# A change to a kernel

A Trainium2 kernel in Tile for eight cores. Each change is traced through the code before it is run; then its result is given, and at the end why.

## The inputs

From the reference program:

~~~python
kernel_name = 'mk_seq_preln_d1_jaxref_r4_9157f5'
~~~

The reference program's inputs, by name, type and shape, before any split over the cores:

~~~text
L0_attn_hidden_states: bfloat16 [2, 1024, 512]
L0_attn_residual: bfloat16 [2, 512, 512]
L0_attn_W_in: bfloat16 [512, 2368]
L0_attn_conv_w: bfloat16 [1280, 4]
L0_attn_conv_b: bfloat16 [1280]
L0_attn_A_log: bfloat16 [64]
L0_attn_D: bfloat16 [64]
L0_attn_dt_bias: bfloat16 [64]
L0_attn_norm_w: bfloat16 [1024]
L0_attn_W_out: bfloat16 [1024, 512]
L0_attn_mup_vector: bfloat16 [2368]
L0_ffn_gate_w: bfloat16 [1408, 512]
L0_ffn_up_w: bfloat16 [1408, 512]
L0_ffn_down_w: bfloat16 [512, 1408]
L0_ffn_gate_s: bfloat16 [1408]
L0_ffn_up_s: bfloat16 [1408]
L0_ffn_down_s: bfloat16 [512]
~~~

## The kernel

This version passes the check below. Lines that stand in the diff are not repeated here, as marked.

~~~python
from concourse import mybir, bass
from contextlib import ExitStack
from concourse.libnrt import (
    TRN2_NUM_CORES_PER_NODE as NODE,
    PhysicalAddress,
    get_dma_mask_from_physical,
    logical_to_physical_core_id,
)
ACT = mybir.ActivationFunctionType
ALU = mybir.AluOpType
BF = mybir.dt.bfloat16
F32 = mybir.dt.float32
H = 64
NCH = 10
GROUPS = [list(range(8))]
def input_shard_spec():
    return {}
def pick(mask, n, taken=0):
    free = [e for e in range(16) if mask >> e & 1 and not taken >> e & 1][:n]
    assert len(free) == n, (hex(mask), hex(taken), n)
    return sum(1 << e for e in free)
def transfer(arm, rank, engines, taken, sem, src, dst):
    phys = logical_to_physical_core_id(arm.logical - arm.logical % 8 + rank, arm.node_id_4 & 1, trn_type="TRN2")
    mask = pick(get_dma_mask_from_physical(arm.pa.phys, phys), engines, taken)
    pa = PhysicalAddress.from_phys(phys)
    return mask, bass.RemoteDMATransfer(
        dma_engine_mask=mask, srcs=[src], dsts=[bass.Dst(dst, rid=pa.rid, pnc=pa.pnc, write_sem=sem)],
        alu_op=bass.HOSTGEN_ALU_COPY)
def pair(w2, n=8):
    q, h, _ = w2.shape
    return w2.unsqueeze(2).to_broadcast([q, h, n, 2])
def heads(x):
    return x.rearrange("q (h t two) -> q h t two", h=H, two=2)
def kernel(tc, ins, outs):
    nc = tc.nc
    V, S, G, T, Y = nc.vector, nc.scalar, nc.gpsimd, nc.tensor, nc.sync
    hs = ins["L0_attn_hidden_states"][:, :, :].rearrange("b l c -> (b l) c")
    W_in = ins["L0_attn_W_in"]
    conv_w, conv_b = ins["L0_attn_conv_w"], ins["L0_attn_conv_b"]
    mup = ins["L0_attn_mup_vector"]
    out = outs[0][:, :, :].rearrange("b l c -> (b l) c")
    pid = nc.partition_id()
    with ExitStack() as es:
        cp = es.enter_context(tc.sbuf_pool(name="const", bufs=1))
# ... lines 45 to 106 stand in the diff
                        pattern=[[-1, 128]], channel_multiplier=1)
        G.affine_select(out=LE[:], in_=ones[:], compare_op=ALU.is_ge, fill=0.0, base=0,
                        pattern=[[1, 128]], channel_multiplier=-1)
        SM = cp.tile([128, 128], BF, name="SM")
        CM = cp.tile([128, 128], BF, name="CM")
        H0 = cp.tile([128, 128], BF, name="H0")
# ... lines 113 to 154 stand in the diff
            V.tensor_scalar(xo, xin, mv[:n, 0:1], rs[:n], ALU.subtract, ALU.mult)
        xn = wp.tile([128, 2, 512], BF, name="xn", tag="xn")
        xnh = wp.tile([3, 512], BF, name="xnh")
        for i in range(2):
            layernorm(xt[:, i, :], 128, xn[:, i, :])
        layernorm(xh[:], 3, xnh[:], valid[0:3, 0:1])
        xnT = wp.tile([128, 4, 259], BF, name="xnT")
        for i in range(2):
            p = small((128, 4, 128), BF)
            for k in range(4):
                T.transpose(p[:, k, :], xn[:, i, k * 128:(k + 1) * 128], ident[:])
            S.copy(xnT[:, :, 3 + i * 128:3 + (i + 1) * 128], p[:])
# ... lines 167 to 186 stand in the diff
        S.activation(u1[:], u1[:], ACT.Exp, scale=-1.0)
        S.activation(u1[:], u1[:], ACT.Ln, bias=1.0)
        V.scalar_tensor_tensor(dt[:], v[:], 0.0, u1[:], ALU.max, ALU.add)
        V.scalar_tensor_tensor(af[:], dt[:], -1.0, aneg[:].unsqueeze(1).to_broadcast([128, 2, 64]),
# ... lines 191 to 196 stand in the diff
            for n, (m, i) in enumerate(terms):
                T.matmul(o, m[:], af[:, i, :], start=(n == 0), stop=(n == len(terms) - 1))
        expo(pw1[:, 0, :], (SM, 0))
        expo(pw1[:, 1, :], (SL, 0))
        expo(pw1[:, 2, :], (SL, 0), (H0, 1))
        expo(pw1[:, 3, :], (SL, 0), (ones, 1))
        expo(pw1[:, 4, :], (SM, 1))
        expo(pw1[:, 5, :], (SL, 1))
        expo(pw1[:, 6, :], (CM, 0))
        expo(pw1[:, 7, :], (CM, 1))
        expo(pw2[:, 0, :], (LE, 0))
        expo(pw2[:, 1, :], (ones, 0), (LE, 1))
        expo(pw2[:, 2, :], (ones, 0), (ones, 1))
        ew = wp.tile([128, 6, 64, 2], BF, name="ew")
        ee = wp.tile([128, 2, 64], F32, name="ee")
        ef = wp.tile([128, 2, 64], F32, name="ef")
        pay = wp.tile([128, 1152], BF, name="pay")
        S.activation(ew[:], pw1[:, 0:6, :].unsqueeze(3).to_broadcast([128, 6, 64, 2]), ACT.Exp)
        S.activation(ee[:], pw1[:, 6:8, :], ACT.Exp)
# ... lines 216 to 229 stand in the diff
            for k in range(4):
                T.matmul(p[:], win[:, k, 1024 + j * 128:1024 + (j + 1) * 128], xnT[:, k, :],
                         start=(k == 0), stop=(k == 3))
            if n % 2:
# ... lines 234 to 249 stand in the diff
                for j in range(hlf * 4, hlf * 4 + 4):
# ... lines 251 to 265 stand in the diff
        p = big()
        for hlf in range(2):
# ... lines 268 to 274 stand in the diff
                r = arm.logical % 8
                taken, tr = 0, []
                for d, n in ((1, 5), (2, 5), (3, 6)):
                    m, t = transfer(arm, r - r % 4 + (r + d) % 4, n, taken, cc.sems[0].sem, pay[:], every[:, d - 1, :])
                    taken |= m
# ... lines 280 to 285 stand in the diff
        gsc = wp.tile([128, 384], BF, name="gsc")
        V.tensor_copy(gsc[:], g00[:])
        gm = wp.tile([128, 2, 64], BF, name="gm")
        for i in range(2):
            b0 = 0 if i == 0 else 256
# ... lines 291 to 320 stand in the diff
                sl = slice(hlf * 512, (hlf + 1) * 512)
                if i == 0:
                    T.matmul(yi[64:128, sl], gsc[0:64, 64:128], xw[(0, 1)][0:64, sl], start=True, stop=True)
                else:
                    T.matmul(yi[0:64, sl], gsc[:, 128:192], xw[(0, 2)][:, sl], start=True, stop=True)
# ... lines 326 to 359 stand in the diff
        V.tensor_scalar(coef[:, 0, :], e1, valid[:, 1:2], None, ALU.mult)
        V.scalar_tensor_tensor(coef[:, 1, :], e1, valid[:, 2:3], e2, ALU.mult, ALU.mult)
        sin = wp.tile([128, 3, 1024], BF, name="sin")
        V.tensor_scalar(sin[:, 0, :], every[:, 0, 0:1024], valid[:, 0:1], None, ALU.mult)
        for d in (1, 2):
# ... lines 365 to 395 stand in the diff
                T.matmul(po[:], gt[:, j, ti], wo[:, j, :], start=(j == 0), stop=(j == 7))
            junk = wp.tile([128, 128], BF, name="junk", tag="junk", bufs=2)
# ... lines 398 to 426 stand in the diff
                V.tensor_tensor(fin[:, i, :], p[:], x2[:, i, :], ALU.add)
                for arm in tc.SwitchCoreId([mybir.EngineType.Pool], n=4 * NODE):
                    r = arm.logical % 8
                    m, t = transfer(arm, 0, 16 if r < 4 else 8, 0, cc.sems[i].sem, fin[:, i, :], fall[:, i, r, :])
# ... lines 431 to 436 stand in the diff
~~~

## The check

Each version is built for the chip and then run in the instruction-level simulator with its race detector on. The run must end, and the outputs must be finite and agree with the reference within bounds. A version can fail by a data race, a semaphore race, a deadlock, NaN or inf, wrong values, a read of memory that it has not written, or a refusal by the build. The simulator fills memory that was never written with NaN and refuses most reads of bytes that still belong to an earlier tile. Tile gives a tile its slot at its first write; tiles of one tag take their slots in the order in which the code first writes them, while other ready work may be reordered; a deadlock over slots is found when the kernel is built.

## Change 1, to the kernel above

~~~diff
--- before.py
+++ after.py
@@ -45,62 +45,53 @@
         wp = es.enter_context(tc.sbuf_pool(name="work", bufs=1))
         ps = es.enter_context(tc.psum_pool(name="ps", bufs=4))
         pb = es.enter_context(tc.psum_pool(name="pb", bufs=2))
-        es.enter_context(tc.manual_schedule(engines={mybir.EngineType.Activation}))
+        es.enter_context(tc.manual_schedule(engines={mybir.EngineType.Activation, mybir.EngineType.SP}))
         def small(shape=(128, 512), dtype=F32):
             return ps.tile(list(shape), dtype, name="small", tag="small")
         def big():
             return pb.tile([128, 1024], F32, name="big", tag="big")
         xt = wp.tile([128, 2, 512], BF, name="xt")
         xh = wp.tile([3, 512], BF, name="xh")
-        for i in range(2):
-            Y.dma_start(out=xt[:, i, :], in_=hs[bass.ds(pid * 256 + i * 128, 128), :])
-        Y.dma_start(out=xh[:], in_=hs[bass.ds((pid + 7) % 8 * 256 + 253, 3), :])
+        S.dma_start(out=xt[:], in_=hs[bass.ds(pid * 256, 256), :].rearrange("(i p) c -> p i c", i=2))
+        S.dma_start(out=xh[:], in_=hs[bass.ds((pid + 7) % 8 * 256 + 253, 3), :])
+        rows = cp.tile([28, 128], BF, name="rows")
+        cwr = cp.tile([10, 512], BF, name="cwr")
+        Y.dma_start(out=cwr[:], in_=conv_w[:, :].rearrange("(j c) k -> j (c k)", c=128))
+        Y.dma_start(out=rows[0:18, :], in_=mup[0:2304].rearrange("(r c) -> r c", c=128))
+        Y.dma_start(out=rows[18:28, :], in_=conv_b[:].rearrange("(r c) -> r c", c=128))
         win = cp.tile([128, 4, 2368], BF, name="win")
         wv = W_in[:, :].rearrange("(k p) c -> p k c", p=128)
         Y.dma_start(out=win[:, :, 2048:2368], in_=wv[:, :, 2048:2368])
-        Y.dma_start(out=win[:, :, 1024:1536], in_=wv[:, :, 1024:1536])
-        Y.dma_start(out=win[:, :, 1536:2048], in_=wv[:, :, 1536:2048])
-        Y.dma_start(out=win[:, :, 0:1024], in_=wv[:, :, 0:1024])
-        NR = 54
-        rows = cp.tile([NR, 128], BF, name="rows")
-        r0 = 0
-        idx = {}
-        for nm, src, lo, n in (
-            ("mz", mup, 0, 8), ("mx", mup, 1024, 10), ("cb", conv_b, 1024, 2),
-            ("nw", ins["L0_attn_norm_w"], 0, 8), ("gs", ins["L0_ffn_gate_s"], 0, 11),
-            ("us", ins["L0_ffn_up_s"], 0, 11), ("ds", ins["L0_ffn_down_s"], 0, 4),
-        ):
-            S.dma_start(out=rows[r0:r0 + n, :],
-                        in_=src[lo:lo + n * 128].rearrange("(r c) -> r c", c=128))
-            idx[nm] = r0
-            r0 += n
-        cwr = cp.tile([10, 512], BF, name="cwr")
-        S.dma_start(out=cwr[:], in_=conv_w[:, :].rearrange("(j c) k -> j (c k)", c=128))
-        cbrow = cp.tile([1, 1024], BF, name="cbrow")
-        S.dma_start(out=cbrow[:], in_=conv_b[0:1024].unsqueeze(0))
         dtp = cp.tile([128, 4, 64], BF, name="dtp")
         S.dma_start(out=dtp[:, 0, :], in_=mup[2304:2368].partition_broadcast(128))
         S.dma_start(out=dtp[:, 1, :], in_=ins["L0_attn_dt_bias"][:].partition_broadcast(128))
         S.dma_start(out=dtp[:, 2, :], in_=ins["L0_attn_A_log"][:].partition_broadcast(128))
-        S.dma_start(out=dtp[:, 3, :], in_=ins["L0_attn_D"][:].partition_broadcast(128))
-        dsb = cp.tile([128, 512], BF, name="dsb")
-        S.dma_start(out=dsb[:], in_=ins["L0_ffn_down_s"][:].partition_broadcast(128))
+        S.preload_act_table_set("natural_log_exp_and_others")
+        Y.dma_start(out=win[:, :, 1024:1536], in_=wv[:, :, 1024:1536])
+        Y.dma_start(out=win[:, :, 1536:2048], in_=wv[:, :, 1536:2048])
+        Y.dma_start(out=win[:, :, 0:1024], in_=wv[:, :, 0:1024])
         gT = cp.tile([128, 4, 1408], BF, name="gT")
         uT = cp.tile([128, 4, 1408], BF, name="uT")
-        dT = cp.tile([128, 11, 512], BF, name="dT")
         wo = cp.tile([128, 8, 512], BF, name="wo")
+        dwn = cp.tile([128, 4, 1408], BF, name="dwn")
         gw, uw, dw = ins["L0_ffn_gate_w"], ins["L0_ffn_up_w"], ins["L0_ffn_down_w"]
         for k in range(4):
             Y.dma_start_transpose(out=gT[:, k, :], in_=gw[:, k * 128:(k + 1) * 128])
-            Y.dma_start_transpose(out=uT[:, k, :], in_=uw[:, k * 128:(k + 1) * 128])
-        for k in range(11):
-            Y.dma_start_transpose(out=dT[:, k, :], in_=dw[:, k * 128:(k + 1) * 128])
         Y.dma_start(out=wo[:], in_=ins["L0_attn_W_out"][:, :].rearrange("(k p) c -> p k c", p=128))
+        Y.dma_start(out=dwn[:], in_=dw[:, :].rearrange("(k p) c -> p k c", p=128))
         ident = cp.tile([128, 128], BF, name="ident")
         ones = cp.tile([128, 128], BF, name="ones")
         G.memset(ones[:], 1.0)
         G.affine_select(out=ident[:], in_=ones[:], compare_op=ALU.is_equal, fill=0.0, base=0,
                         pattern=[[-1, 128]], channel_multiplier=1)
+        vtab = cp.tile([128, 3, 8], F32, name="vtab")
+        G.memset(vtab[:], 1.0)
+        for d in (1, 2, 3):
+            G.memset(vtab[:, d - 1, :].rearrange("q (b c) -> q b c", b=2)[:, :, 0:d], 0.0)
+        mhalf = cp.tile([128, 1], F32, name="mhalf")
+        G.memset(mhalf[:], -0.5)
+        valid = cp.tile([128, 3], F32, name="valid")
+        V.tensor_copy(valid[:].unsqueeze(2), vtab[:, :, bass.ds(pid, 1)])
         SL = cp.tile([128, 128], BF, name="SL")
         LE = cp.tile([128, 128], BF, name="LE")
         G.affine_select(out=SL[:], in_=ones[:], compare_op=ALU.is_gt, fill=0.0, base=0,
@@ -113,42 +104,32 @@
         TM = cp.tile([128, 64], BF, name="TM")
         G.tensor_copy(SM[:], SL[:])
         G.memset(SM[64:128, 0:64], 0.0)
+        G.tensor_copy(TM[0:64, :], LE[0:64, 0:64])
+        G.tensor_copy(TM[64:128, :], LE[64:128, 64:128])
         G.tensor_copy(CM[:], LE[:])
         G.memset(CM[0:64, 64:128], 0.0)
         G.memset(H0[0:64, :], 1.0)
         G.memset(H0[64:128, :], 0.0)
-        G.tensor_copy(TM[0:64, :], LE[0:64, 0:64])
-        G.tensor_copy(TM[64:128, :], LE[64:128, 64:128])
-        vtab = cp.tile([128, 3, 8], F32, name="vtab")
-        G.memset(vtab[:], 1.0)
-        for d in (1, 2, 3):
-            for c in range(8):
-                if c % 4 < d:
-                    G.memset(vtab[:, d - 1, c:c + 1], 0.0)
-        valid = cp.tile([128, 3], F32, name="valid")
-        V.tensor_copy(valid[:].unsqueeze(2), vtab[:, :, bass.ds(pid, 1)])
-        mhalf = cp.tile([128, 1], F32, name="mhalf")
-        G.memset(mhalf[:], -0.5)
-        pt = small((128, 64), BF)
-        T.transpose(pt[:, 0:NR], rows[:], ident[0:NR, 0:NR])
-        prm = cp.tile([128, NR], F32, name="prm")
-        V.tensor_copy(prm[:], pt[:, 0:NR])
+        yib = [wp.tile([128, 1024], BF, name=f"yib{i}") for i in range(2)]
+        G.memset(yib[0][0:64, :], 0.0)
         pc = small((128, 40), BF)
         for k in range(4):
             T.transpose(pc[:, k * 10:(k + 1) * 10],
                         cwr[:].rearrange("j (c k) -> j k c", k=4)[:, k, :], ident[0:10, 0:10])
+        pt = small((128, 28), BF)
+        T.transpose(pt[:], rows[:], ident[0:28, 0:28])
+        prm = cp.tile([128, 28], F32, name="prm")
+        V.tensor_copy(prm[:], pt[:])
         cwm = cp.tile([128, 4, 10], F32, name="cwm")
         V.tensor_tensor(cwm[:], pc[:].rearrange("q (k j) -> q k j", k=4),
-                        prm[:, idx["mx"]:idx["mx"] + 10].unsqueeze(1).to_broadcast([128, 4, 10]), ALU.mult)
-        def col(nm, j):
-            return prm[:, idx[nm] + j:idx[nm] + j + 1]
+                        prm[:, 8:18].unsqueeze(1).to_broadcast([128, 4, 10]), ALU.mult)
         def layernorm(xin, n, xo, scale_extra=None):
             st = wp.tile([128, 6], F32, name="st", tag="st", bufs=4)
             mv = wp.tile([128, 2], F32, name="mv", tag="mv", bufs=4)
             rs = wp.tile([128, 1], F32, name="rs", tag="rs", bufs=4)
             V.bn_stats(st[:n], xin)
             V.bn_aggr(mv[:n], st[:n])
-            G.tensor_scalar(rs[:n], mv[:n, 1:2], 1e-5, None, ALU.add)
+            V.tensor_scalar(rs[:n], mv[:n, 1:2], 1e-5, None, ALU.add)
             G.tensor_tensor(rs[:n], rs[:n], mhalf[:n], ALU.pow)
             if scale_extra is not None:
                 G.tensor_tensor(rs[:n], rs[:n], scale_extra, ALU.mult)
@@ -167,20 +148,20 @@
         p = small((128, 4, 4), BF)
         for k in range(4):
             T.transpose(p[:, k, 0:3], xnh[:, k * 128:(k + 1) * 128], ident[0:3, 0:3])
-        S.copy(xnT[:, :, 0:3], p[:, :, 0:3])
+        V.tensor_copy(xnT[:, :, 0:3], p[:, :, 0:3])
         pd = small((128, 2, 64))
         for i in range(2):
             for k in range(4):
                 T.matmul(pd[:, i, :], xnT[:, k, 3 + i * 128:3 + (i + 1) * 128], win[:, k, 2304:2368],
                          start=(k == 0), stop=(k == 3))
         aneg = cp.tile([128, 64], F32, name="aneg")
-        S.activation(aneg[:], dtp[:, 2, :], ACT.Exp)
         v = wp.tile([128, 2, 64], F32, name="v")
         u1 = wp.tile([128, 2, 64], F32, name="u1")
         dt = wp.tile([128, 2, 64], F32, name="dt")
         dt2 = wp.tile([128, 2, 64, 2], BF, name="dt2")
         a2 = wp.tile([128, 2, 64, 2], BF, name="a2")
         af = wp.tile([128, 2, 64], BF, name="af")
+        S.activation(aneg[:], dtp[:, 2, :], ACT.Exp)
         V.tensor_tensor(v[:], pd[:], dtp[:, 0, :].unsqueeze(1).to_broadcast([128, 2, 64]), ALU.mult)
         V.tensor_tensor(v[:], v[:], dtp[:, 1, :].unsqueeze(1).to_broadcast([128, 2, 64]), ALU.add)
         S.activation(u1[:], v[:], ACT.Abs)
@@ -191,6 +172,13 @@
                                ALU.mult, ALU.mult)
         V.tensor_copy(a2[:], af[:].unsqueeze(3).to_broadcast([128, 2, 64, 2]))
         V.tensor_copy(dt2[:], dt[:].unsqueeze(3).to_broadcast([128, 2, 64, 2]))
+        am = []
+        for i, eng in ((0, V), (1, G)):
+            t = wp.tile([128, 64, 64], BF, name="am", tag="am", bufs=2)
+            eng.tensor_tensor(t[:].rearrange("q h (t two) -> q h t two", two=2), pair(a2[:, i], 32),
+                              TM[:].rearrange("q (t two) -> q t two", two=2).unsqueeze(1).to_broadcast([128, 64, 32, 2]),
+                              ALU.mult)
+            am.append(t)
         pw1 = small((128, 8, 64))
         pw2 = small((128, 3, 64))
         def expo(o, *terms):
@@ -216,14 +204,11 @@
         S.activation(ef[:], pw2[:, 0:2, :], ACT.Exp)
         S.activation(pay[:, 1024:1152].rearrange("q (h two) -> q h two", two=2),
                      pw2[:, 2, :].unsqueeze(2).to_broadcast([128, 64, 2]), ACT.Exp)
-        wd = wp.tile([128, 6, 64, 2], BF, name="wd")
-        V.tensor_tensor(wd[:, 0:4], ew[:, 0:4], dt2[:, 0].unsqueeze(1).to_broadcast([128, 4, 64, 2]), ALU.mult)
-        V.tensor_tensor(wd[:, 4:6], ew[:, 4:6], dt2[:, 1].unsqueeze(1).to_broadcast([128, 2, 64, 2]), ALU.mult)
         dk = cp.tile([128, NCH, 4, 128], BF, name="dk")
         order = [8, 9, 0, 1, 2, 3, 4, 5, 6, 7]
         for j in order:
             for k in range(4):
-                V.tensor_scalar(dk[:, j, k, :], ident[:], cwm[:, k, j:j + 1], None, ALU.mult)
+                (G if j >= 4 and j < 8 else V).tensor_scalar(dk[:, j, k, :], ident[:], cwm[:, k, j:j + 1], None, ALU.mult)
         pT = wp.tile([128, NCH, 260], BF, name="pT", tag="pT")
         for n, j in enumerate(order):
             p = small((128, 259))
@@ -234,16 +219,19 @@
                 S.copy(pT[:, j, 0:259], p[:])
             else:
                 V.tensor_copy(pT[:, j, 0:259], p[:])
-        BT = wp.tile([128, 256], BF, name="BT")
-        CT = wp.tile([128, 256], BF, name="CT")
-        for j, o in ((8, BT), (9, CT)):
-            p = small((128, 256))
-            for k in range(4):
-                T.matmul(p[:], dk[:, j, k, :], pT[:, j, k:k + 256], start=(k == 0), stop=(k == 3))
-            S.activation(o[:], p[:], ACT.Silu, bias=col("cb", j - 8))
-        xs = wp.tile([128, 2, 1024], BF, name="xs", tag="xs")
+        wd = wp.tile([128, 6, 64, 2], BF, name="wd")
+        V.tensor_tensor(wd[:, 0:4], ew[:, 0:4], dt2[:, 0].unsqueeze(1).to_broadcast([128, 4, 64, 2]), ALU.mult)
+        V.tensor_tensor(wd[:, 4:6], ew[:, 4:6], dt2[:, 1].unsqueeze(1).to_broadcast([128, 2, 64, 2]), ALU.mult)
+        cbrow = cp.tile([1, 1024], BF, name="cbrow")
+        G.dma_start(out=cbrow[:], in_=conv_b[0:1024].unsqueeze(0))
+        pbc = small((128, 2, 256))
+        for j in (8, 9):
+            for k in range(4):
+                T.matmul(pbc[:, j - 8, :], dk[:, j, k, :], pT[:, j, k:k + 256], start=(k == 0), stop=(k == 3))
+        px = []
         for i in range(2):
             p = big()
+            px.append(p)
             for hlf in range(2):
                 T.matmul(p[:, hlf * 512:(hlf + 1) * 512], ones[0:1, :], cbrow[:, hlf * 512:(hlf + 1) * 512],
                          start=True, stop=False)
@@ -251,15 +239,28 @@
                     for k in range(4):
                         T.matmul(p[:, j * 128:(j + 1) * 128], pT[:, j, i * 128 + k:i * 128 + k + 128],
                                  dk[:, j, k, :], start=False, stop=(j % 4 == 3 and k == 3))
-            S.activation(xs[:, i, :], p[:], ACT.Silu)
+        L = [wp.tile([128, 64, 64], BF, name=f"L{i}") for i in range(2)]
+        def decays(i):
+            for b in range(8):
+                p = small((128, 8, 64))
+                T.matmul(p[:], SM[:], am[i][:, b * 8:(b + 1) * 8, :], start=True, stop=True)
+                S.activation(L[i][:, b * 8:(b + 1) * 8, :], p[:], ACT.Exp)
+        decays(0)
+        BT = wp.tile([128, 256], BF, name="BT")
+        CT = wp.tile([128, 256], BF, name="CT")
+        for n, o in ((0, BT), (1, CT)):
+            S.activation(o[:], pbc[:, n, :], ACT.Silu, bias=prm[:, 26 + n:27 + n])
+        xs = wp.tile([128, 2, 1024], BF, name="xs", tag="xs")
+        for i in range(2):
+            S.activation(xs[:, i, :], px[i][:], ACT.Silu)
         Bt = wp.tile([128, 2, 128], BF, name="Bt")
         p = small((128, 2, 128), BF)
         for i in range(2):
             T.transpose(p[:, i, :], BT[:, i * 128:(i + 1) * 128], ident[:])
         V.tensor_copy(Bt[:], p[:])
-        def scaled(nm, i, w2):
-            t = wp.tile([128, 1024], BF, name=nm)
-            V.tensor_tensor(heads(t[:]), heads(xs[:, i, :]), pair(w2), ALU.mult)
+        def scaled(nm, i, w2, eng=V, **kw):
+            t = wp.tile([128, 1024], BF, name=nm, **kw)
+            eng.tensor_tensor(heads(t[:]), heads(xs[:, i, :]), pair(w2), ALU.mult)
             return t
         xwe0 = scaled("xwe0", 0, wd[:, 3])
         xwe1 = scaled("xwe1", 1, wd[:, 5])
@@ -268,7 +269,8 @@
             sl = slice(hlf * 512, (hlf + 1) * 512)
             T.matmul(p[:, sl], Bt[:, 0, :], xwe0[:, sl], start=True, stop=False)
             T.matmul(p[:, sl], Bt[:, 1, :], xwe1[:, sl], start=False, stop=True)
-        V.tensor_copy(pay[:, 0:1024], p[:])
+        V.tensor_copy(pay[:, 0:512], p[:, 0:512])
+        S.copy(pay[:, 512:1024], p[:, 512:1024])
         every = wp.tile([128, 3, 1152], BF, name="every")
         with tc.collective(replica_groups=GROUPS, shared_outs=[every[:]], sems=1, alternate_barrier_sems=True) as cc:
             for arm in tc.SwitchCoreId([mybir.EngineType.Pool], n=4 * NODE):
@@ -280,6 +282,8 @@
                     tr.append(t)
                 cc.remote_dma_fused(tr)
             cc.wait_inc(cc.sems[0], 16, acquire=[every[:]])
+        for k in range(4):
+            Y.dma_start_transpose(out=uT[:, k, :], in_=uw[:, k * 128:(k + 1) * 128])
         g00 = small((128, 384))
         T.matmul(g00[:, 0:256], BT[:, 0:128], CT[:, 0:256], start=True, stop=True)
         T.matmul(g00[:, 256:384], BT[:, 128:256], CT[:, 128:256], start=True, stop=True)
@@ -291,30 +295,29 @@
             for c in range(2):
                 rr = slice(c * 64, (c + 1) * 64)
                 V.tensor_tensor(gm[rr, i, :], gsc[rr, b0 + c * 64:b0 + (c + 1) * 64], TM[rr, :], ALU.mult)
-        Ms = []
-        for i in range(2):
-            am = wp.tile([128, 64, 64], BF, name="am", tag="am", bufs=1)
-            V.tensor_tensor(am[:].rearrange("q h (t two) -> q h t two", two=2), pair(a2[:, i], 32),
-                            TM[:].rearrange("q (t two) -> q t two", two=2).unsqueeze(1).to_broadcast([128, 64, 32, 2]),
-                            ALU.mult)
-            L = wp.tile([128, 64, 64], BF, name="L", tag="L", bufs=2)
-            for b in range(8):
-                p = small((128, 8, 64))
-                T.matmul(p[:], SM[:], am[:, b * 8:(b + 1) * 8, :], start=True, stop=True)
-                S.activation(L[:, b * 8:(b + 1) * 8, :], p[:], ACT.Exp)
-            V.tensor_tensor(L[:], L[:], gm[:, i].unsqueeze(1).to_broadcast([128, 64, 64]), ALU.mult)
-            Ms.append(L)
+        dD = cp.tile([128, 64], BF, name="dD")
+        G.dma_start(out=dD[:], in_=ins["L0_attn_D"][:].partition_broadcast(128))
         D2 = cp.tile([128, 64, 2], BF, name="D2")
-        G.tensor_copy(D2[:], dtp[:, 3, :].unsqueeze(2).to_broadcast([128, 64, 2]))
+        G.tensor_copy(D2[:], dD[:].unsqueeze(2).to_broadcast([128, 64, 2]))
+        rowsB = cp.tile([30, 128], BF, name="rowsB")
+        for lo, n, nm in ((0, 8, "L0_attn_norm_w"), (8, 11, "L0_ffn_gate_s"), (19, 11, "L0_ffn_up_s")):
+            G.dma_start(out=rowsB[lo:lo + n, :], in_=ins[nm][:].rearrange("(r c) -> r c", c=128))
+        rowsC = cp.tile([4, 128], BF, name="rowsC")
+        G.dma_start(out=rowsC[:], in_=ins["L0_ffn_down_s"][:].rearrange("(r c) -> r c", c=128))
         ysb = wp.tile([128, 2, 1024], BF, name="ysb")
-        xw = {}
-        xw[(0, 1)] = scaled("xw01", 0, wd[:, 0])
-        xw[(0, 2)] = scaled("xw02", 0, wd[:, 1])
-        xw[(0, 3)] = scaled("xw03", 0, wd[:, 2])
-        xw[(1, 3)] = scaled("xw13", 1, wd[:, 4])
-        for i in range(2):
-            xD = scaled(f"xD{i}", i, D2[:])
+        def local_y(i):
+            for q in range(2):
+                V.tensor_tensor(L[i][:, q * 32:(q + 1) * 32, :], L[i][:, q * 32:(q + 1) * 32, :],
+                                gm[:, i].unsqueeze(1).to_broadcast([128, 32, 64]), ALU.mult)
             xdt = scaled(f"xdt{i}", i, dt2[:, i])
+            xw = {}
+            if i == 0:
+                xw[(0, 1)] = scaled("xw01", 0, wd[:, 0])
+            else:
+                xw[(0, 2)] = scaled("xw02", 0, wd[:, 1])
+                xw[(0, 3)] = scaled("xw03", 0, wd[:, 2], G)
+                xw[(1, 3)] = scaled("xw13", 1, wd[:, 4], G)
+            xD = scaled(f"xD{i}", i, D2[:], G)
             yi = big()
             lo = 64 if i == 0 else 0
             for hlf in range(2):
@@ -326,34 +329,43 @@
                     T.matmul(yi[64:128, sl], gsc[:, 192:256], xw[(0, 3)][:, sl], start=True, stop=False)
                     T.matmul(yi[64:128, sl], gsc[0:64, 256 + 64:256 + 128], xw[(1, 3)][0:64, sl],
                              start=False, stop=True)
-            yib = wp.tile([128, 1024], BF, name=f"yib{i}")
-            V.tensor_tensor(yib[lo:128, :].rearrange("q (h p) -> q h p", h=H),
+            V.tensor_tensor(yib[i][lo:128, :].rearrange("q (h p) -> q h p", h=H),
                             yi[lo:128, :].rearrange("q (h p) -> q h p", h=H),
                             ee[lo:128, i, :].unsqueeze(2).to_broadcast([128 - lo, 64, 16]), ALU.mult)
-            if lo:
-                G.memset(yib[0:lo, :], 0.0)
             y = big()
             for h in range(H):
                 for c in range(2):
                     rr = slice(c * 64, (c + 1) * 64)
-                    T.matmul(y[rr, h * 16:(h + 1) * 16], Ms[i][rr, h, :], xdt[rr, h * 16:(h + 1) * 16],
+                    T.matmul(y[rr, h * 16:(h + 1) * 16], L[i][rr, h, :], xdt[rr, h * 16:(h + 1) * 16],
                              start=(h % 32 == 0), stop=False)
             for hlf in range(2):
                 sl = slice(hlf * 512, (hlf + 1) * 512)
                 T.matmul(y[:, sl], ident[:], xD[:, sl], start=False, stop=False)
-                T.matmul(y[:, sl], ident[:], yib[:, sl], start=False, stop=True)
+                T.matmul(y[:, sl], ident[:], yib[i][:, sl], start=False, stop=True)
             S.copy(ysb[:, i, :], y[:])
         sz = wp.tile([128, 8, 256], BF, name="sz")
-        for j in range(8):
+        def zproj(j):
             p = small((128, 256))
             for k in range(4):
                 T.matmul(p[:], win[:, k, j * 128:(j + 1) * 128], xnT[:, k, 3:259],
                          start=(k == 0), stop=(k == 3))
-            S.activation(sz[:, j, :], p[:], ACT.Silu, scale=col("mz", j))
+            S.activation(sz[:, j, :], p[:], ACT.Silu, scale=prm[:, j:j + 1])
+        decays(1)
+        local_y(0)
+        for j in range(8):
+            zproj(j)
+        local_y(1)
+        pt = small((128, 36), BF)
+        T.transpose(pt[:, 0:30], rowsB[:], ident[0:30, 0:30])
+        T.transpose(pt[:, 30:34], rowsC[:], ident[0:4, 0:4])
+        prmB = cp.tile([128, 34], F32, name="prmB")
+        V.tensor_copy(prmB[:], pt[:, 0:34])
         for k in range(8):
-            G.tensor_scalar(wo[:, k, :], wo[:, k, :], col("nw", k), None, ALU.mult)
-        for k in range(11):
-            G.tensor_tensor(dT[:, k, :], dT[:, k, :], dsb[:], ALU.mult)
+            V.tensor_scalar(wo[:, k, :], wo[:, k, :], prmB[:, k:k + 1], None, ALU.mult)
+        dsd = cp.tile([128, 4, 128], BF, name="dsd")
+        for k in range(4):
+            V.tensor_scalar(dsd[:, k, :], ident[:], prmB[:, 30 + k:31 + k], None, ALU.mult)
+        dT = cp.tile([128, 11, 512], BF, name="dT")
         coef = wp.tile([128, 2, 128], BF, name="coef")
         e1 = every[:, 0, 1024:1152]
         e2 = every[:, 1, 1024:1152]
@@ -365,31 +377,33 @@
             V.tensor_tensor(heads(sin[:, d, :]), heads(every[:, d, 0:1024]),
                             pair(coef[:, d - 1, :].rearrange("q (h two) -> q h two", two=2)), ALU.mult)
         yc = wp.tile([128, 2, 1024], BF, name="yc")
-        for i in range(2):
+        gt = wp.tile([128, 8, 256], BF, name="gt", tag="xs")
+        x2 = wp.tile([128, 2, 512], F32, name="x2")
+        xn2 = wp.tile([128, 2, 512], BF, name="xn2", tag="xn")
+        xn2T = wp.tile([128, 4, 256], BF, name="xn2T")
+        def finish_ssm(i):
+            ti = slice(i * 128, (i + 1) * 128)
             p = big()
             for hlf in range(2):
                 sl = slice(hlf * 512, (hlf + 1) * 512)
                 for d in range(3):
-                    T.matmul(p[:, sl], CT[:, i * 128:(i + 1) * 128], sin[:, d, sl], start=(d == 0), stop=(d == 2))
-            V.tensor_tensor(yc[:, i, :].rearrange("q (h p) -> q h p", h=H), p[:].rearrange("q (h p) -> q h p", h=H),
-                            ef[:, i, :].unsqueeze(2).to_broadcast([128, 64, 16]), ALU.mult)
-        gt = wp.tile([128, 8, 256], BF, name="gt", tag="xs")
-        for jj in range(4):
-            p = small((128, 2, 256))
-            for j2 in range(2):
-                j = jj * 2 + j2
-                for i in range(2):
-                    o = p[:, j2, i * 128:(i + 1) * 128]
-                    T.matmul(o, ysb[:, i, j * 128:(j + 1) * 128], ident[:], start=True, stop=False)
-                    T.matmul(o, yc[:, i, j * 128:(j + 1) * 128], ident[:], start=False, stop=True)
-            V.tensor_tensor(gt[:, jj * 2:jj * 2 + 2, :], p[:], sz[:, jj * 2:jj * 2 + 2, :], ALU.mult)
-        x2 = wp.tile([128, 2, 512], F32, name="x2")
-        xn2 = wp.tile([128, 2, 512], BF, name="xn2", tag="xn")
-        xn2T = wp.tile([128, 4, 256], BF, name="xn2T")
-        for i in range(2):
-            ti = slice(i * 128, (i + 1) * 128)
+                    T.matmul(p[:, sl], CT[:, ti], sin[:, d, sl], start=(d == 0), stop=(d == 2))
+                V.tensor_tensor(yc[:, i, sl].rearrange("q (h p) -> q h p", h=32),
+                                p[:, sl].rearrange("q (h p) -> q h p", h=32),
+                                ef[:, i, hlf * 32:(hlf + 1) * 32].unsqueeze(2).to_broadcast([128, 32, 16]), ALU.mult)
+            p = big()
+            for hlf in range(2):
+                for j in range(hlf * 4, hlf * 4 + 4):
+                    T.matmul(p[:, j * 128:(j + 1) * 128], ysb[:, i, j * 128:(j + 1) * 128], ident[:],
+                             start=(j % 4 == 0), stop=False)
+                for j in range(hlf * 4, hlf * 4 + 4):
+                    T.matmul(p[:, j * 128:(j + 1) * 128], yc[:, i, j * 128:(j + 1) * 128], ident[:],
+                             start=False, stop=True)
+                V.tensor_tensor(gt[:, hlf * 4:hlf * 4 + 4, ti],
+                                p[:, hlf * 512:(hlf + 1) * 512].rearrange("q (j t) -> q j t", j=4),
+                                sz[:, hlf * 4:hlf * 4 + 4, ti], ALU.mult)
+            pg = small((128, 128))
             po = small((128, 512))
-            pg = small((128, 128))
             for j in range(8):
                 T.matmul(pg[:], gt[:, j, ti], gt[:, j, ti], start=(j == 0), stop=(j == 7))
             for j in range(8):
@@ -398,29 +412,41 @@
             ss = wp.tile([128, 1], F32, name="ss", tag="ss", bufs=2)
             V.scalar_tensor_tensor(junk[:], pg[:], 1.0, ident[:], ALU.mult, ALU.mult, accum_out=ss[:])
             rg = wp.tile([128, 1], F32, name="rg", tag="rg", bufs=2)
-            G.tensor_scalar(rg[:], ss[:], 1.0 / 1024, 1e-5, ALU.mult, ALU.add)
+            V.tensor_scalar(rg[:], ss[:], 1.0 / 1024, 1e-5, ALU.mult, ALU.add)
             G.tensor_tensor(rg[:], rg[:], mhalf[:], ALU.pow)
             V.scalar_tensor_tensor(x2[:, i, :], po[:], rg[:], xt[:, i, :], ALU.mult, ALU.add)
             layernorm(x2[:, i, :], 128, xn2[:, i, :])
             p = small((128, 4, 128), BF)
             for k in range(4):
                 T.transpose(p[:, k, :], xn2[:, i, k * 128:(k + 1) * 128], ident[:])
-            S.copy(xn2T[:, :, ti], p[:])
+            V.tensor_copy(xn2T[:, :, ti], p[:])
         hd = wp.tile([128, 11, 256], BF, name="hd", tag="pT")
+        def gate_up(i):
+            ti = slice(i * 128, (i + 1) * 128)
+            for m in range(11):
+                p = small((128, 2, 128))
+                for n, w in ((0, gT), (1, uT)):
+                    for k in range(4):
+                        T.matmul(p[:, n, :], w[:, k, m * 128:(m + 1) * 128], xn2T[:, k, ti],
+                                 start=(k == 0), stop=(k == 3))
+                sg = wp.tile([128, 128], BF, name="sg", tag="sg", bufs=3)
+                S.activation(sg[:], p[:, 0, :], ACT.Silu, scale=prmB[:, 8 + m:9 + m])
+                V.scalar_tensor_tensor(hd[:, m, ti], p[:, 1, :], prmB[:, 19 + m:20 + m], sg[:], ALU.mult, ALU.mult)
+        finish_ssm(0)
         for m in range(11):
-            pg = small((128, 256))
-            pu = small((128, 256))
-            for k in range(4):
-                T.matmul(pg[:], gT[:, k, m * 128:(m + 1) * 128], xn2T[:, k, :], start=(k == 0), stop=(k == 3))
-            for k in range(4):
-                T.matmul(pu[:], uT[:, k, m * 128:(m + 1) * 128], xn2T[:, k, :], start=(k == 0), stop=(k == 3))
-            sg = wp.tile([128, 256], BF, name="sg", tag="sg", bufs=3)
-            S.activation(sg[:], pg[:], ACT.Silu, scale=col("gs", m))
-            V.scalar_tensor_tensor(hd[:, m, :], pu[:], col("us", m), sg[:], ALU.mult, ALU.mult)
+            p = small((128, 512))
+            for k in range(4):
+                T.matmul(p[:, k * 128:(k + 1) * 128], dwn[:, k, m * 128:(m + 1) * 128], dsd[:, k, :],
+                         start=True, stop=True)
+            S.copy(dT[:, m, :], p[:])
+        gate_up(0)
+        finish_ssm(1)
         fin = wp.tile([128, 2, 512], BF, name="fin")
         fall = wp.tile([128, 2, 8, 512], BF, name="fall")
         with tc.collective(replica_groups=GROUPS, shared_outs=[fall[:]], sems=2, alternate_barrier_sems=True) as cc:
             for i in range(2):
+                if i:
+                    gate_up(1)
                 p = small((128, 512))
                 for m in range(11):
                     T.matmul(p[:], hd[:, m, i * 128:(i + 1) * 128], dT[:, m, :], start=(m == 0), stop=(m == 10))
@@ -431,6 +457,5 @@
                     cc.remote_dma_fused([t])
                     if r == 0:
                         cc.wait_inc(cc.sems[i], 4 * 16 + 4 * 8, acquire=[fall[:, i]])
-            for i in range(2):
                 with tc.If(pid == 0):
                     Y.dma_start(out=out.rearrange("(r i p) c -> p i r c", r=8, i=2)[:, i], in_=fall[:, i])
~~~

### Trace

1. The diff in order, without judgement.
   - Hunk 1: SP joins the manual schedule. Loads are reordered. `rows` goes 54→28 partitions. `dsb` goes and `dwn [128,4,1408]` arrives. The `uT` and `dT` transposes leave, and `vtab`, `mhalf` and `valid` move up.
   - Hunk 2: `yib` is allocated early, `prm` has 28 columns, and one add in `layernorm` moves to V.
   - Hunks 3–5: a copy moves to V, `am` takes two buffers with one product on G, and part of `dk` goes to G.
   - Hunks 6–8: `wd` and `cbrow` move, `pbc` holds B and C in one bank, `px` holds two `big` tiles, `L0`/`L1` are named, and `decays` appears. `pay` is evacuated by two engines.
   - Hunks 9–11: `uT` transposes follow the collective. `dD`, `rowsB` and `rowsC` are added. `local_y` and `zproj` are added, and `prmB` and `dsd` feed a matmul-built `dT`.
   - Hunks 12–14: `finish_ssm` and `gate_up` are added, and the output DMA joins the `i` loop.

2. Parameter indices. `rows[0:18]` takes 2304 elements of `mup`, so columns 0–7 are z and 8–17 are x. `rows[18:28]` takes `conv_b`, so chunks 8 and 9 are columns 26 and 27, which `prm[:, 26 + n:27 + n]` reads. `prmB` holds norm at 0–7, gate at 8–18, up at 19–29 and down at 30–33. `prmB[:, 8 + m:9 + m]` ends at 18, `19 + m` ends at 29 and `30 + k` ends at 33. All agree.

3. The validity table. `"q (b c) -> q b c", b=2` makes c run 0–3, and `[:, :, 0:d]` zeroes c < d in both halves. For d=2 these are entries 0, 1, 4 and 5, the set that `c % 4 < d` gave.

4. Is `dT` still the scaled transpose? `dwn[p,k,f] = dw[k*128+p, f]`, and `dsd[:, k, :]` is a diagonal of the down scales. The matmul gives `out[f,c] = dw[k*128+c, f] * ds[k*128+c]` at column `k*128+c`. For m=0, m=5 and m=10 the slices are 0:128, 640:768 and 1280:1408, inside 1408. Values agree.

5. PSUM bits. In `finish_ssm`, j=0 has `start=True` and clears the whole 2 KiB bank. Then j=1..3 find clear bits and overwrite, and the `yc` matmuls meet set bits. At j=4 the second bank is cleared. In `pbc`, chunk 9's start clears the bits of chunk 8's finished sum but not its data. The Trainium skill says `first_mm` clears bits and not data, so both sums survive.

6. PSUM slots. Four `small` tiles take four banks, and two `big` tiles of 4096 bytes take four more: eight of eight. Can `decays(0)` starve while `pbc` is held? ACT runs eight Exps before the Silu on `pbc`. Three other slots rotate, each freed by its Exp. `px` holds both `big` slots until the two `xs` Silus, which need no `big`. The state product comes after them. No cycle appears.

7. New GpSimd operands: `a2`, `TM`, `ident`, `cwm`, `xs`, `wd` and `D2` are all in SBUF, so the PSUM ban is not touched. The adds in `layernorm` and on `ss` move to V and are ordinary. The `uT` transposes come after the collective's wait, and `gate_up(0)` is their first reader.

8. SBUF space. Growth is `dwn` at 4*1408*2 = 11264 bytes per partition and the second `am` at 64*64*2 = 8192. Does it fit? All tiles of `cp` and `wp` are printed, so the sum can be formed.
   - `cp`: `win` 18944; `gT`, `uT`, `dwn` and `dT` 4*11264 = 45056; `wo` 8192; `dk` 10240; `cbrow` 2048; `cwr` and `dsd` 2048; `dtp` 512.
   - Twelve tiles of 256 (`rows`, `ident`, `ones`, `SL`, `LE`, `SM`, `CM`, `H0`, `aneg`, `D2`, `rowsB`, `rowsC`) are 3072. `TM` and `dD` are 256. `vtab`, `mhalf`, `valid`, `prm`, `cwm` and `prmB` are 520.
   - `cp` total: 90888.

9. `wp`, in bytes.
   - `xt` 2048, `xh` 1024, `yib` 4096, `xn` 2048, `xnh` 1024, `xnT` 2072: 12312.
   - `v`, `u1`, `dt` 1536; `dt2`, `a2` 1024; `af` 256: running 15128.
   - `am` 16384, `L0`/`L1` 16384: 47896.
   - `ew` 1536, `ee` and `ef` 1024, `pay` 2304, tag `pT` (larger user `hd`) 5632, `wd` 1536: 59928.
   - `BT`, `CT`, `Bt` 1536; tag `xs` 4096: 65560.
   - Ten `scaled` tiles (`xwe0`, `xwe1`, `xdt0`, `xdt1`, `xw01`, `xw02`, `xw03`, `xw13`, `xD0`, `xD1`) at 2048: 86040.
   - `every` 6912, `gsc` 768, `gm` 256, `ysb` 4096, `sz` 4096, `coef` 512, `sin` 6144, `yc` 4096, `x2` 4096, `xn2T` 2048: 119064.
   - `junk` 512, `sg` 768, `fin` 2048, `fall` 16384: 138776. The small statistics (`st`, `mv`, `rs`, `ss`, `rg`) add 160: 138936.
   - Both pools: 229824 bytes, without any padding.

10. The SBUF page of the Trainium skill gives 224 KiB active per partition, 229376 bytes, and about 208 KiB, 212992 bytes, after the descriptor scratch. The sum is about 17,000 bytes over the usable figure and 448 over the raw memory.

11. Does the same count contradict the passing kernel? Its `cp` lacks `dwn`, `dsd`, `dD`, `rowsB`, `rowsC` and `prmB`, has `dsb` 1024 and `prm` 216: 78952. Its `wp` has one `am` and three `sg` of 512: 131512. Together 210464, which is about 2,400 under the usable figure of about 208 KiB. The count agrees with a kernel that fits.

12. Could slots be shared after all? Sharing goes by tag. The code shares only `xn`/`xn2`, `pT`/`hd` and `xs`/`gt`, already counted once. `scaled(..., **kw)` accepts a tag, but no printed call passes one, so each name keeps its own space. `xwe0` and `xwe1` must coexist for the state matmuls, so one shared default slot is not the reading. Partial-partition tiles such as `xh [3,512]` still reserve their bytes on all partitions. Both pools stay open in the one `ExitStack`, so nothing is returned early.

13. Remaining place: the output DMA for i=0 follows `acquire=[fall[:, i]]`, and the i=1 transfers write a disjoint part of `fall`. No fault shows there. How the builder treats an `If` with SP under manual scheduling is not printed and carries no weight.

14. Weighing: arithmetic and indices close. The SBUF sum does not: 19 KiB of new tiles meet about 2.5 KiB of room. This fault is met at allocation on every schedule, before any instruction runs. The forecast is a refusal by the build for lack of SBUF space.

Verdict before the run: the build refuses it (chance of passing: 6 in 100).

### Result

The version was refused by the build.

~~~text
ValueError: Not enough space for pool "work" with 136.03125 kb per partition, max_allocated=0 in MemoryType.SB. There was 119 kb per partition left
Pool allocated at kernel.py:63
~~~

## Why change 1 failed

Another version passed the same check. Against the failing version (the hunks that bear on the fault; 2 others are left out):

~~~diff
--- before.py
+++ after.py
@@ -59,7 +59,7 @@
         Y.dma_start(out=cwr[:], in_=conv_w[:, :].rearrange("(j c) k -> j (c k)", c=128))
         Y.dma_start(out=rows[0:18, :], in_=mup[0:2304].rearrange("(r c) -> r c", c=128))
         Y.dma_start(out=rows[18:28, :], in_=conv_b[:].rearrange("(r c) -> r c", c=128))
-        win = cp.tile([128, 4, 2368], BF, name="win")
+        win = cp.tile([128, 4, 2368], BF, name="win", tag="win")
         wv = W_in[:, :].rearrange("(k p) c -> p k c", p=128)
         Y.dma_start(out=win[:, :, 2048:2368], in_=wv[:, :, 2048:2368])
         dtp = cp.tile([128, 4, 64], BF, name="dtp")
@@ -365,7 +365,7 @@
         dsd = cp.tile([128, 4, 128], BF, name="dsd")
         for k in range(4):
             V.tensor_scalar(dsd[:, k, :], ident[:], prmB[:, 30 + k:31 + k], None, ALU.mult)
-        dT = cp.tile([128, 11, 512], BF, name="dT")
+        dT = cp.tile([128, 11, 512], BF, name="dT", tag="win")
         coef = wp.tile([128, 2, 128], BF, name="coef")
         e1 = every[:, 0, 1024:1152]
         e2 = every[:, 1, 1024:1152]
@@ -442,8 +442,8 @@
         gate_up(0)
         finish_ssm(1)
         fin = wp.tile([128, 2, 512], BF, name="fin")
-        fall = wp.tile([128, 2, 8, 512], BF, name="fall")
-        with tc.collective(replica_groups=GROUPS, shared_outs=[fall[:]], sems=2, alternate_barrier_sems=True) as cc:
+        fall = [wp.tile([128, 8, 512], BF, name="fall", tag="am", bufs=2) for i in range(2)]
+        with tc.collective(replica_groups=GROUPS, shared_outs=[fall[0][:], fall[1][:]], sems=2, alternate_barrier_sems=True) as cc:
             for i in range(2):
                 if i:
                     gate_up(1)
~~~

The pool `work` needs more bytes per partition than are left. With each tile padded to 32 bytes, its printed tiles add up to 139296 bytes, exactly the message's 136.03125 kb. `const` adds up to 90976 bytes padded the same way. The message leaves 119 kb, 121856 bytes, so `work` is 17440 bytes too large.

The two large additions are `dwn` with 11264 bytes in `const`, which lowers what is left, and the second `am` buffer with 8192 in `work`. In this kernel tiles share space only through a common tag, and `dT` and `fall` each had space of their own.

The repair gives `dT` the tag of `win`, saving 11264 bytes, and splits `fall` into two tiles of 8192 bytes under `tag="am", bufs=2`, saving 16384. Then `work` needs 122912 bytes and, by the message's figure, 133120 are left. Neither saving suffices alone: with only `fall` shared, 122912 exceeds 121856; with only `dT` shared, 139296 exceeds 133120.

This cures the shortage: the old tenants are read for the last time earlier, `win` in `zproj` and `am` in `decays`, before the new ones are first written. The deciding rule comes from the message, with the sharing rule from the tag code; the SBUF page's figure of about 208 KiB agrees.

On a chip. The build refuses this version, so no program exists and nothing reaches a chip.

The trace in hindsight. The forecast was right. Steps 9 and 10 decided it: 138936 bytes for `wp`, and 139296 once padded, as the message prints. Step 11's 210464 for the passing kernel recounts correctly.

Step 12 is false in "shares only": `st`, `mv`, `rs` and `sg` also reuse slots over calls; the sums counted those by `bufs`, so nothing changes.

The result settles the doubt about sharing in step 12. It does not test the values in steps 2 to 4, the PSUM bits of step 5 or the slot order of step 6.

To carry over. When a change adds large tiles or buffers to a kernel that nearly fills SBUF, add up every pool per partition, counting each tag at its largest tile times `bufs`. Tiles without a shared tag or `offset=`, in pools that are open together, keep their own space even when their lifetimes do not meet.
